# A change to a kernel

A Trainium2 kernel in raw Bass. Each change is traced through the code before it is run; then its result is given, and at the end why.

## The inputs

From the reference program:

~~~python
kernel_name = 'mk_cond_seq_d2_seqx_r2_cb07d2'
~~~

The reference program's inputs, by name, type and shape:

~~~text
x: float32 [32, 128, 512]
cond_2048: float32 [32, 1024]
mask_BxS_ik0: int32 [32, 128]
mask_BxSx1_fk1: float32 [32, 128, 1]
L0_cond_norm_scale: float32 [512]
L0_cond_norm_bias: float32 [512]
L0_cond_Wq: float32 [512, 512]
L0_cond_bq: float32 [512]
L0_cond_Wk: float32 [512, 512]
L0_cond_bk: float32 [512]
L0_cond_Wv: float32 [512, 512]
L0_cond_bv: float32 [512]
L0_cond_film_emb_W: float32 [1024, 1024]
L0_cond_film_emb_b: float32 [1024]
L0_cond_film_norm_scale: float32 [512]
L0_cond_film_norm_bias: float32 [512]
L0_cond_film_out_W: float32 [512, 512]
L0_cond_film_out_b: float32 [512]
L1_cond_ln_w: float32 [512]
L1_cond_ln_b: float32 [512]
L1_cond_Wq: float32 [512, 512]
L1_cond_bq: float32 [512]
L1_cond_Wk: float32 [512, 512]
L1_cond_bk: float32 [512]
L1_cond_Wv: float32 [512, 512]
L1_cond_bv: float32 [512]
L1_cond_W_emb: float32 [1024, 1024]
L1_cond_b_emb: float32 [1024]
L1_cond_ln2_w: float32 [512]
L1_cond_ln2_b: float32 [512]
L1_cond_W_out: float32 [512, 512]
L1_cond_b_out: float32 [512]
~~~

## The kernel

This version passes the check below. Parts that the changes do not touch are left out, as marked.

~~~python
from contextlib import ExitStack
import concourse.bass as bass
from concourse import mybir
F32 = mybir.dt.float32
F32R = mybir.dt.float32r
I32 = mybir.dt.int32
ALU = mybir.AluOpType
ACT = mybir.ActivationFunctionType
AX = mybir.AxisListType
P = 128
VECTORS = ["norm_scale", "norm_bias", "bk", "film_scale", "film_bias", "film_b"]
MATS = ["k", "v", "q", "o"]
EPS = 1e-5
BIG = 2.0 ** 127
HUGE = 3.0e38
def build_blocks(nc, x, cond, mask0, mask1, weights, film_w, vec_rows, bias_rows, out):
    B, T, D = x.shape
    E = cond.shape[1]
    C = D // P
    EC = E // P
    NT = 2 * B
    PAIR = 2 * T
    Q = P // 32
    HEAD = [D // 16, D // 8]
    NSTEP = NT
    VROWS = vec_rows.shape[0] // 2
# ... lines 27 to 33 left out
    with ctx:
        def sb(name, shape, dt=F32):
            return ctx.enter_context(nc.sbuf_tensor(name, shape, dt))
        def sem(name):
            return ctx.enter_context(nc.semaphore(name))
        X = sb("X", [P, B, D])
        WH = [sb(f"WH_{m}", [P, C, D], F32R) for m in MATS]
        WL = [sb(f"WL_{m}", [P, C, D], F32R) for m in MATS]
        STAGE = sb("STAGE", [P, C, D])
        XN = sb("XN", [P, 2, D])
        XS = sb("XS", [P, Q, 2, C, 32])
        XT = sb("XT", [P, Q, 2, C, 32])
        QS = sb("QS", [P, Q, 2, C, 32])
        QT = sb("QT", [P, Q, 2, C, 32])
# ... lines 48 to 50 left out
        SK = sb("SK", [P, 2, 4, T])
        KT = sb("KT", [P, Q, 2, 4, 32])
        EK = sb("EK", [P, Q, 2, 2, 2, 32])
        SQ = sb("SQ", [P, D])
        VV = sb("VV", [P, 3, D])
        EQ = sb("EQ", [P, D])
        ATT = sb("ATT", [P, 2, 2 * (P + Q)])
        YN = sb("YN", [P, D])
        Z = sb("Z", [P, D])
# ... lines 60 to 64 left out
        ident = sb("ident", [P, P])
        VALID = [sb(f"VALID{l}", [P, B]) for l in range(2)]
        CT = sb("CT", [P, EC, B])
        G = sb("G", [P, C, B])
        U = sb("U", [P, C, B])
        FA = [sb(f"FA{l}", [P, C, B]) for l in range(2)]
        FC = [sb(f"FC{l}", [P, C, B]) for l in range(2)]
        VC = sb("VC", [P, 2 * VROWS])
        FOLD = sb("FOLD", [P, B])
        half = sb("half", [P, 1])
        RING = 8
        BNX, BNY = sb("BNX", [P, 6]), sb("BNY", [P, 6])
        MVX = sb("MVX", [P, RING, 2])
        RSX = sb("RSX", [P, RING])
        VEX = sb("VEX", [P, 1])
        NBX = sb("NBX", [P, RING])
        MVY = sb("MVY", [P, 2])
        RSY = sb("RSY", [P, 1])
# ... lines 83 to 90 stand in the diff
        RQ = sb("RQ", [P, 16])
        XD = nc.dram_tensor("x_turned", [2, P, Q, 2 * C * 32], F32, kind="Internal").ap()
        KD = nc.dram_tensor("k_turned", [2, P, Q, 2 * C * 32], F32, kind="Internal").ap()
        QD = nc.dram_tensor("qy_turned", [2, P, Q, 2, C * 32], F32, kind="Internal").ap()
        ones = EK[:, 0, :, :, :, :].rearrange("p a t c n -> p (a t c n)")[:, 0:P]
        VR = H[0:2 * VROWS, 0:P]
        COND = XS[0:B, :, :, :, :].rearrange("b q t c n -> b (q t c n)")
        CTH = [Z[0:B, :], EQ[0:B, :]]
        ROWS = QS[0:B, :, :, :, :].rearrange("b q h c n -> b (q h c n)")
        MI = ROWS[:, 0:T].bitcast(I32)
        MF = ROWS[:, T:2 * T]
        MT = ROWS[:, 2 * T:3 * T]
        XF1 = QT[:, 0:2, :, :, :].rearrange("p a h c n -> p a (h c n)")
        STAGES = [STAGE, X[:, 8:12, :], X[:, 12:16, :]] + [STAGE] * 5
# ... lines 105 to 107 left out
        PS = ctx.enter_context(nc.psum_tensor("PS", [P, 8, 512], F32))
        B_K, B_V, B_Q, B_XK, B_O, B_TY, B_Y = 0, 1, 2, 3, 4, 5, 6
        B_ATT = B_XK
# ... lines 111 to 117 stand in the diff
        ld_vec, ld_mask, ld_cond = sem("ld_vec"), sem("ld_mask"), sem("ld_cond")
        ld_bias = [sem(f"ld_bias{n}") for n in range(6)]
        ld_mb = [sem(f"ld_mb{n}") for n in range(2)]
        st_out = sem("st_out")
        pool_const, pool_x, pool_y = sem("pool_const"), sem("pool_x"), sem("pool_y")
        pool_own, pool_bo = sem("pool_own"), sem("pool_bo")
        pool_mb, pool_q = sem("pool_mb"), sem("pool_q")
        pe_vec, pe_cond, pe_valid, pe_count = sem("pe_vec"), sem("pe_cond"), sem("pe_valid"), sem("pe_count")
        pe_k, pe_v, pe_q, pe_o = sem("pe_k"), sem("pe_v"), sem("pe_q"), sem("pe_o")
        pe_tq, pe_ty, pe_a = sem("pe_tq"), sem("pe_ty"), sem("pe_a")
        pe_att, pe_y, pe_film = sem("pe_att"), sem("pe_y"), sem("pe_film")
        pe_fold, act_cp = sem("pe_fold"), sem("act_cp")
        act_cond, act_w = sem("act_cond"), sem("act_w")
        act_ek, act_eq, act_z, act_t = sem("act_ek"), sem("act_eq"), sem("act_z"), sem("act_t")
        act_v, act_hh, act_xf, act_xh = sem("act_v"), sem("act_hh"), sem("act_xf"), sem("act_xh")
        dve_v, dve_q, pool_xl = sem("dve_v"), sem("dve_q"), sem("pool_xl")
        dve_vec, dve_cond, dve_mask = sem("dve_vec"), sem("dve_cond"), sem("dve_mask")
        dve_qm, dve_stat = sem("dve_qm"), sem("dve_stat")
        dve_ka, dve_kt, dve_zero = sem("dve_ka"), sem("dve_kt"), sem("dve_zero")
        st_xd, st_kd = [sem(f"st_xd{n}") for n in range(2)], [sem(f"st_kd{n}") for n in range(2)]
        ld_ek = [sem(f"ld_ek{n}") for n in range(2)]
        dve_xn, dve_xl, dve_x = sem("dve_xn"), sem("dve_xl"), sem("dve_x")
# ... lines 140 to 142 left out
        dve_mask_rows, dve_valid = sem("dve_mask_rows"), sem("dve_valid")
        dve_h, dve_hl, dve_film, dve_own = sem("dve_h"), sem("dve_hl"), sem("dve_film"), sem("dve_own")
        dve_re, pool_kn, pool_hl = sem("dve_re"), sem("pool_kn"), sem("pool_hl")
# ... lines 146 to 153 left out
        FILM_SLOTS = [2, 3, 9, 13, 17, 21]
        FIRST = 2
# ... lines 156 to 170 left out
        def x_pair_at(s):
            g = (s + 3) // 2
            return [g] if s % 2 == 1 and FIRST <= g < NT // 2 else []
# ... lines 174 to 177 left out
        LOW_ON_DVE = [range(C), range(C), [1, 2, 3], [0, 2], [0, 2, 3], range(C), [0, 2], [0, 2]]
# ... lines 179 to 181 left out
        SLOTS = range(NT - 1)
# ... lines 183 to 193 left out
        def bank_ty(o):
            return B_ATT if o == t2 else B_K if o == t0 else B_TY
        def hl_of(o):
            return XL[0][:, 0:2, :].rearrange("p c n -> p (c n)") if o in (t0, t2) else HL[:, :]
# ... lines 198 to 204 stand in the diff
            elif o == t0:
                eng.wait_ge(dve_xs, NT - 2 * FIRST)
            else:
                eng.wait_ge(dve_hl, o - t0)
        def wait_hh_free(eng, o):
            if o == t0:
                eng.wait_ge(pe_q, t0 + 1)
# ... lines 212 to 221 stand in the diff
            for c in chunks:
                wait_weights(eng, w, c)
                eng.wait_ge(act_w, C * w + c + 1)
                eng.tensor_tensor(WL[w % 4][:, c, :], STAGES[w][:, c, :], WH[w % 4][:, c, :].bitcast(F32),
                                  ALU.subtract).then_inc(low_w[w][c], 1)
        def load_second(eng, w, chunks=range(C)):
            src = weights[1][w % 4].rearrange("(c p) n -> p c n", p=P)
            for c in chunks:
# ... lines 230 to 235 stand in the diff
            dst = MB[g % 2][:, :].bitcast(I32) if l == 0 else MB[g % 2][:, :]
            eng.dma_start(dst, src.partition_broadcast(P)).then_inc(ld_mb[g % 2], 16)
        block = ctx.enter_context(nc.Block())
        @block.sync
        def _(eng):
            def load_x(n):
                a, k = XLOADS[n]
# ... lines 243 to 249 stand in the diff
                dst = FILM0[:, r, a:a + k] if l == 0 else FILM1[:, r, :]
                if half == 0:
                    eng.wait_ge(pe_film, n)
                eng.dma_start(dst, film_w[l].rearrange("(k p) n -> p k n", p=P)[:, r, a:a + k]).then_inc(ld_film[n], 16)
            def wait_split(w):
                for c in range(C):
                    eng.wait_ge(low_w[w][c], 1)
# ... lines 257 to 259 left out
            def write_x(g):
                eng.wait_ge(dve_xs, 2 * (g - FIRST) + 2)
                eng.dma_start(XD[g % 2], XS[:, :, :, :, :].rearrange("p q t c n -> p q (t c n)")).then_inc(st_xd[g % 2], 16)
            def read_x(g):
                eng.wait_ge(st_xd[g % 2], 16 * ((g - FIRST) // 2 + 1))
                eng.wait_ge(act_xf, 2 * g)
                src = XD[g % 2].rearrange("(q f) a r -> a f q r", q=Q)
                for fq in range(Q):
                    eng.dma_start(XT[32 * fq:32 * fq + 32, :, :, :, :].rearrange("p q t c n -> p q (t c n)"), src[fq])\
                       .then_inc(ld_xt[g % 2], 16)
            def write_qy(s):
                eng.wait_ge(dve_qs, s)
                if s >= 3:
                    eng.wait_ge(dve_ys, s - 2)
                n = 2 if s >= 3 else 1
                eng.dma_start(QD[s % 2, :, :, 0:n, :], QS[:, :, 0:n, :, :].rearrange("p q h c n -> p q (h c n)"))\
                   .then_inc(st_qd[s % 2], 16)
            def read_qy(s):
# ... lines 278 to 285 left out
                src = QD[s % 2, :, :, 0:n, :].rearrange("(q f) a h r -> a f q (h r)", q=Q)
# ... lines 287 to 289 left out
            def write_keys(g):
                eng.wait_ge(dve_kt, 2 * g + 2)
                eng.dma_start(KD[g % 2], KT[:, :, :, :, :].rearrange("p q h a n -> p q (h a n)")).then_inc(st_kd[g % 2], 16)
            def place_keys(g):
                eng.wait_ge(st_kd[g % 2], 16 * (g // 2 + 1))
                if g > 0:
                    eng.wait_ge(pe_att, 2 * g)
                src = KD[g % 2].rearrange("(f t) a r -> a t f r", f=Q)
# ... lines 298 to 309 stand in the diff
            for r in range(3):
                eng.dma_start(BB[:, r, :], bias_rows[r:r + 1].partition_broadcast(P)).then_inc(ld_bias[r], 16)
# ... lines 312 to 319 stand in the diff
                if s == B - 1:
                    load_second_bias(2, pool_bo)
# ... lines 322 to 332 stand in the diff
                    load_second(eng, 5, [1, 0, 2, 3])
                read_qy(s)
                if s == B - 1:
# ... lines 336 to 342 stand in the diff
                        load_second(eng, 6)
                    place_keys(s // 2)
                if s == B - 1:
                    load_second_bias(1, dve_q)
# ... lines 347 to 378 stand in the diff
                        if s == FILM_SLOTS[n] - 4 + 2 * h:
                            load_film(n, h)
                if s == FILM_SLOTS[-1]:
                    eng.wait_ge(pe_film, 6)
# ... lines 383 to 389 left out
        def _(eng):
            eng.memset(ident[:, :], 0.0).then_inc(pool_own, 1)
# ... lines 392 to 435 left out
            def queries(i):
                w = HEAD[i // B]
                eng.wait_ge(dve_qm, i + 1)
                sq = SQ[:, :].rearrange("p (h n) -> p h n", n=w)
                eng.tensor_tensor(sq, sq, QM[:, 0:D // w].unsqueeze(2).to_broadcast([P, D // w, w]), ALU.subtract)\
                   .then_inc(pool_q, 1)
            def x_low(m):
                g, p = divmod(m, 2)
                eng.wait_ge(act_xh, m + 1)
                eng.wait_ge(pe_q, 2 * g - 2)
                dst = slice(2 * p, 2 * p + 2)
                eng.tensor_tensor(XL[g % 2][:, dst, :], XF0[:, :, :], XH[g % 2][:, dst, :].bitcast(F32),
                                  ALU.subtract).then_inc(pool_xl, 1)
            def normalise_keys(i):
                eng.wait_ge(dve_re, i + 1)
                sk = SK[:, i % 2, :, :]
                eng.tensor_tensor(sk, sk, RE[:, :].unsqueeze(2).to_broadcast([P, 4, T]), ALU.mult).then_inc(pool_kn, 1)
            def h_low(o):
                eng.wait_ge(act_hh, o + 1)
                eng.wait_ge(dve_h, o + 1)
                eng.tensor_tensor(hl_of(o), h_of(o), hh_of(o).bitcast(F32), ALU.subtract).then_inc(pool_hl, 1)
            def mask_of_keys(g):
                eng.wait_ge(ld_mb[g % 2], 16 * (g // 2 + 1))
                mb = MB[g % 2][:, :]
                if g < B // 2:
                    ins = eng.tensor_scalar(mb, mb.bitcast(I32), 1.0, -BIG, ALU.is_equal, ALU.mult)
                else:
                    ins = eng.tensor_scalar(mb, mb, 1.0, 1.0e6, ALU.subtract, ALU.mult)
                ins.then_inc(pool_mb, 1)
            root_x(0)
            root_x(1)
            mask_of_keys(0)
# ... lines 468 to 474 stand in the diff
                    split_low(eng, 6, low_on_pool(6))
                    x_low(s + 2)
                    normalise_keys(s)
# ... lines 478 to 481 left out
                if s == B + 1:
# ... lines 483 to 485 left out
                    root_x(s + 5)
                    mask_of_keys((s + 1) // 2)
                    queries(s)
# ... lines 489 to 526 stand in the diff
            root_y(t0)
            queries(t2)
            root_y(t1)
            root_y(t2)
# ... lines 531 to 536 stand in the diff
            eng.dma_start(MF, mask1).then_inc(ld_mask, 16)
            load_mask(eng, 1)
            def split_high(w, chunks=range(C)):
                if w in LAST_USE:
                    eng.wait_ge(LAST_USE[w], B)
                for c in chunks:
                    wait_weights(eng, w, c)
# ... lines 544 to 555 stand in the diff
                y = y_of(o)
                eng.activation(y, y, ACT.Identity, bias=NBY[:, :], scale=RSY[:, :]).then_inc(act_yn, 1)
            def exp_q(j):
                if j < LAST_Q:
                    wait_placed(eng, j + 1)
                    src = QT[:, :, 0, :, :].rearrange("p q c n -> p c q n")
                else:
                    eng.wait_ge(pe_tq, j - LAST_Q + 1)
                    src = PS[:, B_K if j == t1 else B_V, :].rearrange("p (c q n) -> p c q n", c=C, q=Q)
                eng.wait_ge(pe_y, j)
                eng.activation(EQ[:, :].rearrange("p (c q n) -> p c q n", c=C, q=Q), src, ACT.Exp).then_inc(act_eq, 1)
            def film(o):
# ... lines 568 to 589 left out
            def values(i):
                l, b = divmod(i, B)
                eng.wait_ge(dve_v, i + 1)
                eng.wait_ge(dve_mask, 1)
                v = VV[:, i % 3, :]
                eng.activation(v, v, ACT.Copy, scale=VALID[l][:, b:b + 1]).then_inc(act_v, 1)
            def heads(j):
                eng.wait_ge(pe_att, j + 1)
                eng.wait_ge(pe_y, j)
                eng.activation(ATT[:, :, Q:Q + 2 * P], PS[:, B_ATT, :].rearrange("p (b n) -> p b n", b=2), ACT.Copy)\
                   .then_inc(act_att, 1)
            def conditioning_sums(n):
                k = FILM_STEPS[n][2]
                eng.wait_ge(pe_film, n + 1)
                eng.wait_ge(pe_fold, n)
                eng.wait_ge(dve_h, max(FILM_SLOTS[n] - 3, 0))
                eng.activation(Z[:, 0:k], PS[:, B_TY, 0:k], ACT.Copy).then_inc(act_cp, 1)
            def h_high(o):
                eng.wait_ge(dve_h, o + 1)
                wait_hh_free(eng, o)
                eng.activation(hh_of(o), h_of(o), ACT.Copy).then_inc(act_hh, 1)
            def x_turned(m):
                g, p = divmod(m, 2)
                l = g // (B // 2)
                if g < FIRST:
# ... lines 615 to 621 stand in the diff
                for cc in range(2):
                    if g < FIRST:
                        src = PS[:, B_X[p], cc * PAIR:(cc + 1) * PAIR].rearrange("p (t q n) -> p t q n", t=2, q=Q)
                    else:
                        src = XT[:, :, :, 2 * p + cc, :].rearrange("p q t n -> p t q n")
                    f = eng.activation(xf[:, cc, :].rearrange("p (t q n) -> p t q n", t=2, q=Q), src, ACT.Identity,
                                       bias=vec(l, "norm_bias", 2 * p + cc, 1),
                                       scale=vec(l, "norm_scale", 2 * p + cc, 1))
# ... lines 630 to 634 left out
            def norm_x(n):
                g, t = divmod(n, 2)
                eng.wait_ge(pool_x, n + 1)
                if g == FIRST:
                    eng.wait_ge(pe_a, 2 * FIRST)
                else:
                    eng.wait_ge(dve_xs, n - 2 * FIRST - 1)
# ... lines 642 to 656 stand in the diff
                    film(o)
                    norm_y(s - 3)
                    exp_q(j)
# ... lines 660 to 691 left out
                if s == B + 2:
# ... lines 693 to 696 left out
                    x_turned(m)
                    exp_k(i)
                    exp_q(j)
# ... lines 700 to 747 stand in the diff
            exp_q(t0)
            heads(t0)
            h_high(LAST_Y - 1)
# ... lines 751 to 764 left out
        def _(eng):
            def bank(b, a=0, n=512):
                return PS[:, b, a:a + n]
            def split_product(dst, left, right, fresh=None):
                for c in range(C):
# ... lines 770 to 774 left out
                    for a, b in ((0, 0), (0, 1), (1, 0)):
                        mm = eng.matmul(dst, left[a](c), right[b](c), start=(c == 0 and a + b == 0),
                                        stop=(c == C - 1 and a == 1))
                return mm
            def keys(i):
                g, p = divmod(i, 2)
                l = i // B
# ... lines 782 to 792 stand in the diff
                    ws = [lambda c: WH[0][:, c, f:f + P], lambda c: WL[0][:, c, f:f + P]]
                    dst = bank(bank_k(i), cc * PAIR, PAIR)
                    mm = split_product(dst, ws, xs, fresh=(4 * l if i % B == 0 and cc == 0 else None))
                mm.then_inc(pe_k, 1)
# ... lines 797 to 801 left out
            def values(i):
                eng.wait_ge(dve_v, i)
                project_x(i, 1, bank(B_V), pe_v)
            def queries(i):
                eng.wait_ge(dve_q, i)
                project_x(i, 2, bank(B_Q), pe_q)
# ... lines 808 to 845 left out
            def mix(j):
# ... lines 847 to 853 left out
                W = P + Q
# ... lines 855 to 857 left out
                mm.then_inc(pe_y, 1)
            def output(o):
# ... lines 860 to 864 left out
                else:
                    eng.wait_ge(dve_hl, o - LAST_Y + 1)
                    if o == t9:
                        eng.wait_ge(dve_q, NT)
# ... lines 869 to 871 left out
                ws = [lambda c: WH[3][:, c, :], lambda c: WL[3][:, c, :]]
# ... lines 873 to 883 stand in the diff
            def conditioning(n):
                l, a, k = FILM_STEPS[n]
                eng.wait_ge(ld_film[n], 16 if l == 0 else 32)
# ... lines 887 to 892 stand in the diff
                    mm = eng.matmul(PS[g * B:(g + 1) * B, B_TY, 0:k], CT[:, c, :], w[:, c, :],
                                    start=(c < 4), stop=(c >= EC - 4), tile_position=(0, g * B))
                mm.then_inc(pe_film, 1)
            def conditioning_fold(n):
                eng.wait_ge(act_cp, n + 1)
                if n > 0:
                    eng.wait_ge(dve_film, n)
                for c in range(FILM_STEPS[n][2] // P):
                    mm = eng.matmul(bank(B_TY, c * B, B), Z[:, c * P:c * P + P], FOLD[:, :], start=True, stop=True)
                mm.then_inc(pe_fold, 1)
            eng.wait_ge(pool_const, 4)
# ... lines 904 to 934 stand in the diff
                    output(o)
                    attention(j)
# ... lines 937 to 948 stand in the diff
            turn_queries(t1)
            queries(t2)
# ... lines 951 to 965 left out
        def _(eng):
            own = [0]
            def then(ins):
                own[0] += 1
                ins.then_inc(dve_own, 1)
                eng.wait_ge(dve_own, own[0])
            def stat_x(n):
# ... lines 973 to 977 left out
                then(eng.bn_stats(BNX[:, :], X[:, n % B, :]))
                if n >= RING:
# ... lines 980 to 997 stand in the diff
                if t == 0 and g > FIRST:
                    eng.wait_ge(st_xd[(g - 1) % 2], 16 * ((g - 1 - FIRST) // 2 + 1))
                eng.transpose(XS[:, :, t, :, :].rearrange("p q c n -> p c q n"),
                              XN[:, t, :].rearrange("p (c q n) -> p c q n", c=C, q=Q)).then_inc(dve_xs, 1)
            def turn_queries(i):
                eng.wait_ge(pool_q, i + 1)
                if i >= 1:
                    wait_written(eng, i)
                eng.transpose(QS[:, :, 0, :, :].rearrange("p q c n -> p c q n"),
                              SQ[:, :].rearrange("p (c q n) -> p c q n", c=C, q=Q)).then_inc(dve_qs, 1)
            def turn_y(o):
                eng.wait_ge(act_yn, o + 1)
                eng.transpose(QS[:, :, 1, :, :].rearrange("p q c n -> p c q n"),
                              YN[:, :].rearrange("p (c q n) -> p c q n", c=C, q=Q)).then_inc(dve_ys, 1)
            def x_low(m):
# ... lines 1013 to 1018 left out
                eng.tensor_tensor(XL[g % 2][:, dst, :], xf, XH[g % 2][:, dst, :].bitcast(F32),
                                  ALU.subtract).then_inc(dve_xl, 1)
            def keys(i):
# ... lines 1022 to 1028 left out
                then(eng.tensor_tensor(sk.rearrange("p (t c) n -> p c t n", t=2),
                                       PS[:, bank_k(i), :].rearrange("p (c t n) -> p c t n", c=2, t=2), mb, ALU.add))
# ... lines 1031 to 1041 stand in the diff
                eng.wait_ge(pool_kn, i + 1)
                if p == 0 and g > 0:
# ... lines 1044 to 1046 left out
            def queries(i):
# ... lines 1048 to 1054 left out
                eng.tensor_tensor(SQ[:, :], PS[:, B_Q, :], BB[:, 1, :], ALU.add).then_inc(dve_q, 1)
# ... lines 1056 to 1096 left out
            def h_mul(o):
                eng.wait_ge(act_t, o + 1)
                h = h_of(o)
                eng.scalar_tensor_tensor(out=h, in0=h, scalar=1.0, in1=z_of(o),
                                         op0=ALU.add, op1=ALU.mult).then_inc(dve_h, 1)
# ... lines 1102 to 1106 left out
            def add_x(o):
                eng.wait_ge(pe_o, o + 1)
                b = o % B
                eng.wait_ge(pool_bo, o + 1)
                eng.tensor_tensor(X[:, b, :], PS[:, bank_out(o), :], X[:, b, :], ALU.add).then_inc(dve_x, 1)
# ... lines 1112 to 1137 left out
            def start_masks():
                eng.wait_ge(ld_mask, 32)
# ... lines 1140 to 1147 stand in the diff
                    half_c = COND[:, n * D:n * D + D]
                    ins = eng.scalar_tensor_tensor(out=half_c, in0=CTH[n], scalar=1.0, in1=half_c,
                                                   op0=ALU.add, op1=ALU.mult)
                ins.then_inc(dve_cond, 1)
# ... lines 1152 to 1177 stand in the diff
            values(0)
            start_valid()
            norm_x(2)
# ... lines 1181 to 1193 stand in the diff
            queries(1)
            stat_x(4)
# ... lines 1196 to 1203 left out
            stat_x(6)
            stat_x(7)
# ... lines 1206 to 1212 stand in the diff
                    mixed(s - 3)
                    h_mul(o)
# ... lines 1215 to 1227 left out
                if s == B + 1:
# ... lines 1229 to 1234 left out
                    values(i)
                    stat_x(s + 5)
# ... lines 1237 to 1251 stand in the diff
                    h_mul(o)
# ... lines 1253 to 1259 stand in the diff
                    split_low(eng, 4, LOW_ON_DVE[4])
                if s == B + 4:
                    split_low(eng, 7, LOW_ON_DVE[7])
                values(i)
# ... lines 1264 to 1271 stand in the diff
                    key_sums(n)
# ... lines 1273 to 1284 stand in the diff
            h_mul(LAST_Y - 1)
            values(t2)
# ... lines 1287 to 1337 left out
~~~

## The check

Each version is built for the chip and then run in the instruction-level simulator with its race detector on. The run must end, and the outputs must be finite and agree with the reference within bounds. A version can fail by a data race, a semaphore race, a deadlock, NaN or inf, wrong values, a read of memory that it has not written, or a refusal by the build. The simulator fills memory that was never written with NaN and refuses most reads of bytes that still belong to an earlier tile. The race detector takes semaphore waits and drains, with what follows from them, as order. Queue order serves between TensorE's matmuls and transposes, except in the row-tile case below; on another engine it does not order a compute instruction's write after an earlier compute instruction's read, whatever the distance. It also counts as data races, when nothing orders them, two engines on one PSUM bank and 32-partition quadrant, reads included; two matmuls from different row tiles of one tiling mode into one bank and quadrant; and two Pool instructions in which different Q7 cores both read or both write the same 16 partitions, the cores being counted from each operand's start partition. A wait on an engine's compute instruction covers its earlier compute instructions. Most reads of SBUF or PSUM bytes last written under another tensor's name are refused, padding included.

## Change 1, to the kernel above

~~~diff
--- before.py
+++ after.py
@@ -83,8 +83,8 @@
         VEY = sb("VEY", [P, 1])
         KM = sb("KM", [P, 2, 2])
         KB = sb("KB", [P, 2, 2])
-        KN = sb("KN", [P, 2, 2])
-        SE = sb("SE", [P, 4])
+        KN = sb("KN", [P, 2, 2, 2])
+        SE = sb("SE", [P, 2, 4])
         RE = sb("RE", [P, 4])
         NBY = sb("NBY", [P, 1])
         QM = sb("QM", [P, D // min(HEAD)])
@@ -111,7 +111,7 @@
         B_X = [B_XK, B_Y]
         XLOADS = [(0, 1), (1, 1), (2, 2), (4, 4), (8, 4), (12, 4)] + [(n, 2) for n in range(16, B, 2)]
         ld_x = [sem(f"ld_x{n}") for n in range(len(XLOADS))]
-        ld_w = [sem(f"ld_w{n}") for n in range(4)]
+        ld_w = [sem(f"ld_w{n}") for n in range(1, 4)]
         ld_wc = [sem(f"ld_wc{c}") for c in range(C)]
         low_w = [[sem(f"low_w{n}_{c}") for c in range(C)] for n in range(8)]
         ld_film = [sem(f"ld_film{n}") for n in range(6)]
@@ -198,7 +198,7 @@
         def hh_of(o):
             return XH[0][:, 0:2, :].rearrange("p c n -> p (c n)") if o in (t0, t2) else HH[:, :]
         def bank_k(i):
-            return B_TY if i == B + 1 else B_K
+            return B_TY if i in (1, B + 1) else B_K
         def wait_h_free(eng, o):
             if o <= t9:
                 eng.wait_ge(pool_hl, o)
@@ -212,10 +212,12 @@
             else:
                 eng.wait_ge(pe_o, o - 1 if o in (t1, t2) else o)
         def wait_weights(eng, w, c):
-            if w >= 4:
-                eng.wait_ge(ld_wc[c], 16 * (w - 3))
+            if w == 0:
+                eng.wait_ge(ld_wc[c], 16)
+            elif w >= 4:
+                eng.wait_ge(ld_wc[c], 16 * (w - 2))
             elif c == 0:
-                eng.wait_ge(ld_w[w], 16)
+                eng.wait_ge(ld_w[w - 1], 16)
         def low_on_pool(w):
             return [c for c in range(C) if c not in LOW_ON_DVE[w]]
         def split_low(eng, w, chunks):
@@ -230,6 +232,10 @@
                 if w > 4:
                     eng.wait_ge(low_w[w - 1][c], 1)
                 eng.dma_start(STAGE[:, c, :], src[:, c, :]).then_inc(ld_wc[c], 16)
+        def load_first(eng, chunks):
+            src = weights[0][0].rearrange("(c p) n -> p c n", p=P)
+            for c in chunks:
+                eng.dma_start(STAGES[0][:, c, :], src[:, c, :]).then_inc(ld_wc[c], 16)
         def load_mask(eng, g):
             l, r = divmod(g, B // 2)
             src = (mask0, mask1)[l].rearrange("(g t) n -> g (t n)", t=2)[r:r + 1]
@@ -243,7 +249,7 @@
                 eng.dma_start(X[:, a:a + k, :], x[a:a + k].rearrange("b t d -> t b d")).then_inc(ld_x[n], 16)
             def load_w(w):
                 src = weights[0][w].rearrange("(c p) n -> p c n", p=P)
-                eng.dma_start(STAGES[w][:, :, :], src).then_inc(ld_w[w], 16)
+                eng.dma_start(STAGES[w][:, :, :], src).then_inc(ld_w[w - 1], 16)
             def load_film(n, half=None):
                 l, a, k = FILM_STEPS[n]
                 r = slice(0, EC) if half is None else slice(half * EC // 2, (half + 1) * EC // 2)
@@ -298,12 +304,16 @@
                 for tq in range(Q):
                     eng.dma_start(EK[32 * tq:32 * tq + 32, :, :, :, :, :].rearrange("p f h t c n -> p f (h t c n)"), src[tq])\
                        .then_inc(ld_ek[g % 2], 16)
+            def masks_at(s):
+                if s % 2 == 0 and s + 2 < NT:
+                    eng.wait_ge(dve_ka, s)
+                    load_mask(eng, s // 2 + 1)
             def store(b):
                 eng.wait_ge(dve_x, B + b + 1)
                 eng.dma_start(out[b], X[:, b, :]).then_inc(st_out, 16)
             load_x(0)
             load_x(1)
-            load_w(0)
+            load_first(eng, [0, 1])
             load_w(1)
             load_w(2)
             load_x(2)
@@ -312,8 +322,35 @@
             load_film(0)
             load_x(3)
             load_film(1)
-            for s in range(1, NT - 1):
-                pairs = x_pair_at(s) if s > 1 else []
+            write_qy(1)
+            write_keys(0)
+            read_qy(1)
+            place_keys(0)
+            write_qy(2)
+            write_x(2)
+            read_qy(2)
+            read_x(2)
+            wait_split(1)
+            load_x(4)
+            wait_split(0)
+            load_w(3)
+            masks_at(2)
+            write_x(3)
+            write_qy(3)
+            write_keys(1)
+            read_qy(3)
+            place_keys(1)
+            read_x(3)
+            wait_split(2)
+            load_x(5)
+            write_qy(4)
+            read_qy(4)
+            masks_at(4)
+            eng.wait_ge(pe_film, 2)
+            wait_split(3)
+            load_x(6)
+            for s in range(5, NT - 1):
+                pairs = x_pair_at(s)
                 if s != B + 1:
                     for g in pairs:
                         write_x(g)
@@ -322,11 +359,7 @@
                 if s == B + 1:
                     write_keys(s // 2)
                 write_qy(s)
-                if s == 2:
-                    write_x(FIRST)
-                if s <= 3 and s % 2 == 1:
-                    write_keys(s // 2)
-                if 3 < s < B - 1 or s > B + 1:
+                if s != B - 1 and s != B + 1:
                     for g in pairs:
                         read_x(g)
                 if s == B - 1:
@@ -336,7 +369,7 @@
                     for g in pairs:
                         read_x(g)
                 if s % 2 == 1:
-                    if s > 3 and s != B + 1:
+                    if s != B + 1:
                         write_keys(s // 2)
                     if s == B - 1:
                         load_second_bias(0, dve_v)
@@ -347,32 +380,17 @@
                 if s == NT - 2:
                     write_keys(NT // 2 - 1)
                     place_keys(NT // 2 - 1)
-                if s == 2:
-                    read_x(FIRST)
-                    wait_split(1)
-                    load_x(4)
-                    wait_split(0)
-                    load_w(3)
-                if s == 3:
-                    read_x(FIRST + 1)
-                    wait_split(2)
-                    load_x(5)
                 if s == B + 1:
                     for g in pairs:
                         write_x(g)
                         read_x(g)
-                if s % 2 == 0 and s + 2 < NT:
-                    eng.wait_ge(dve_ka, s)
-                    load_mask(eng, s // 2 + 1)
+                masks_at(s)
                 if s == B + 2:
                     load_second(eng, 7)
                 if s >= B + 6 and s % 2 == 0:
                     store(s - B - 6)
                     store(s - B - 5)
-                if s == 4:
-                    eng.wait_ge(pe_film, 2)
-                    wait_split(3)
-                if 4 <= s < 20 and s % 2 == 0:
+                if 4 < s < 20 and s % 2 == 0:
                     load_x(4 + s // 2)
                 for n in range(2, 6):
                     for h in range(2):
@@ -468,7 +486,37 @@
             split_low(eng, 2, low_on_pool(2))
             root_x(2)
             root_x(3)
-            for s in SLOTS:
+            normalise_keys(0)
+            add_bo(0)
+            queries(0)
+            normalise_keys(1)
+            mask_of_keys(1)
+            add_bo(1)
+            queries(1)
+            root_x(4)
+            root_x(5)
+            normalise_keys(2)
+            add_bo(2)
+            root_x(6)
+            root_x(7)
+            queries(2)
+            add_bo(3)
+            root_y(0)
+            x_low(4)
+            normalise_keys(3)
+            x_low(5)
+            root_x(8)
+            mask_of_keys(2)
+            queries(3)
+            split_low(eng, 3, low_on_pool(3))
+            add_bo(4)
+            root_y(1)
+            h_low(0)
+            x_low(6)
+            normalise_keys(4)
+            root_x(9)
+            queries(4)
+            for s in SLOTS[5:]:
                 if s == B:
                     root_y(s - 3)
                     h_low(s - 4)
@@ -489,38 +537,23 @@
                     add_bo(s - 1)
                     add_bo(s)
                     continue
-                if s > 2:
-                    add_bo(s)
-                if s >= 3:
-                    root_y(s - 3)
+                add_bo(s)
+                root_y(s - 3)
                 if s == B - 1:
                     split_low(eng, 4, low_on_pool(4))
                 if s == B + 4:
                     split_low(eng, 7, low_on_pool(7))
-                if s >= 4:
-                    h_low(s - 4)
-                if 3 <= s < NSTEP - 2:
-                    x_low(4 if s == 3 else s + 2)
+                h_low(s - 4)
+                if s < NSTEP - 2:
+                    x_low(s + 2)
                 normalise_keys(s)
-                if s == 3:
-                    x_low(5)
-                if s == 1:
-                    mask_of_keys(1)
-                if s <= 2:
-                    add_bo(s)
                 for n in stats_at(s):
-                    if s > 1:
-                        root_x(n)
-                if s > 2 and s % 2 == 1:
+                    root_x(n)
+                if s % 2 == 1:
                     mask_of_keys((s + 1) // 2)
                 for n in keys_at(s):
                     normalise_keys(n)
                 queries(s)
-                if s == 1:
-                    root_x(4)
-                    root_x(5)
-                if s == 3:
-                    split_low(eng, 3, low_on_pool(3))
             add_bo(t2)
             root_y(t9)
             h_low(LAST_Y - 1)
@@ -531,6 +564,7 @@
         @block.scalar
         def _(eng):
             eng.dma_start(VR, vec_rows).then_inc(ld_vec, 16)
+            load_first(eng, [2, 3])
             load_mask(eng, 0)
             eng.dma_start(COND, cond).then_inc(ld_cond, 16)
             eng.dma_start(MI, mask0).then_inc(ld_mask, 16)
@@ -544,12 +578,13 @@
                     eng.activation(WH[w % 4][:, c, :], STAGES[w][:, c, :], ACT.Copy).then_inc(act_w, 1)
             def exp_k(i):
                 eng.wait_ge(dve_ka, i + 1)
+                eng.wait_ge(dve_re, max(i - 1, 0))
                 p = i % 2
                 for t in range(2):
                     for cc in range(2):
                         a = 2 * t + cc
-                        e = eng.activation(SK[:, p, a, :], SK[:, p, a, :], ACT.Exp, bias=KN[:, t, cc:cc + 1],
-                                           accum_out=SE[:, a:a + 1])
+                        e = eng.activation(SK[:, p, a, :], SK[:, p, a, :], ACT.Exp, bias=KN[:, p, t, cc:cc + 1],
+                                           accum_out=SE[:, p, a:a + 1])
                 e.then_inc(act_ek, 1)
             def norm_y(o):
                 eng.wait_ge(pool_y, o + 1)
@@ -615,7 +650,7 @@
                     eng.wait_ge(pe_a, m + 1)
                 elif p == 0:
                     eng.wait_ge(ld_xt[g % 2], placed_x(g))
-                if m == 0:
+                if g == 0 and p == 0:
                     eng.wait_ge(dve_vec, 1)
                 wait_x_low(eng, m - 1 if m <= 2 * FIRST else m)
                 xf = XF1 if m in (1, 3) else XF0[:, :, :]
@@ -642,15 +677,56 @@
                 r = n % RING
                 eng.activation(XN[:, t, :], X[:, n % B, :], ACT.Identity, bias=NBX[:, r:r + 1],
                                scale=RSX[:, r:r + 1]).then_inc(act_xn, 1)
+            def cond_tanh():
+                eng.wait_ge(ld_cond, 16)
+                for n in range(2):
+                    eng.activation(CTH[n], COND[:, n * D:n * D + D], ACT.Tanh, scale=0.5).then_inc(act_cond, 1)
+            split_high(0, [0])
+            split_high(0, [1])
             x_turned(0)
             x_turned(1)
-            split_high(0)
-            split_high(1)
-            eng.wait_ge(ld_cond, 16)
-            for n in range(2):
-                eng.activation(CTH[n], COND[:, n * D:n * D + D], ACT.Tanh, scale=0.5).then_inc(act_cond, 1)
-            split_high(2)
-            for s in SLOTS:
+            split_high(0, [2])
+            split_high(0, [3])
+            split_high(1, [0, 1])
+            split_high(1, [2, 3])
+            cond_tanh()
+            split_high(2, [0, 1])
+            split_high(2, [2, 3])
+            exp_k(0)
+            exp_k(1)
+            x_turned(2)
+            x_turned(3)
+            values(0)
+            values(1)
+            norm_x(4)
+            conditioning_sums(0)
+            exp_k(2)
+            norm_x(5)
+            exp_q(0)
+            heads(0)
+            values(2)
+            norm_x(6)
+            norm_x(7)
+            norm_y(0)
+            x_turned(4)
+            conditioning_sums(1)
+            exp_k(3)
+            x_turned(5)
+            exp_q(1)
+            heads(1)
+            values(3)
+            split_high(3, [0, 1])
+            split_high(3, [2, 3])
+            norm_x(8)
+            film(0)
+            norm_y(1)
+            x_turned(6)
+            h_high(0)
+            exp_k(4)
+            exp_q(2)
+            heads(2)
+            values(4)
+            for s in SLOTS[5:]:
                 i, j, o, m = s, s - 2, s - 4, s + 2
                 if s == B - 1:
                     norm_x(s + 4)
@@ -700,48 +776,21 @@
                     heads(j)
                     values(i)
                     continue
-                if s == 3:
-                    norm_x(6)
-                    norm_x(7)
                 for n in norm_at(s):
                     norm_x(n)
-                if 0 <= o:
-                    film(o)
-                if s >= 3:
-                    norm_y(s - 3)
-                if s == 1:
-                    exp_k(1)
-                    values(0)
-                if s == 2:
-                    norm_x(4)
-                    conditioning_sums(0)
-                    exp_k(2)
-                    norm_x(5)
-                if s == 3:
-                    x_turned(4)
-                if s > 3 and m < NSTEP:
+                film(o)
+                norm_y(s - 3)
+                if m < NSTEP:
                     x_turned(m)
-                if 0 <= o:
-                    h_high(o)
-                if s >= 3 and s in FILM_SLOTS:
+                h_high(o)
+                if s in FILM_SLOTS:
                     conditioning_sums(FILM_SLOTS.index(s))
-                if s == 0 or s >= 3:
-                    exp_k(i)
-                if s == 0:
-                    x_turned(2)
-                    x_turned(3)
-                if s == 3:
-                    x_turned(5)
-                if 0 <= j:
-                    exp_q(j)
+                exp_k(i)
+                exp_q(j)
                 for n in keys_at(s):
                     exp_k(n)
-                if 0 <= j:
-                    heads(j)
-                if s > 0:
-                    values(i)
-                if s == 3:
-                    split_high(3)
+                heads(j)
+                values(i)
                 if s == B + 3:
                     split_high(7)
             film(LAST_Y - 1)
@@ -782,11 +831,13 @@
                 if i > 0:
                     eng.wait_ge(act_xh, 2 * g + 2)
                     wait_x_low(eng, 2 * g + 2)
-                if i == B + 1:
+                if i == 1:
+                    eng.wait_ge(dve_vec, 1)
+                elif i == B + 1:
                     eng.wait_ge(act_cp, len(FILM_SLOTS))
                     eng.wait_ge(dve_film, len(FILM_SLOTS))
                 else:
-                    eng.wait_ge(dve_ka, i)
+                    eng.wait_ge(dve_ka, i - 1 if i in (2, B + 2) else i)
                 xs = [lambda c: XH[g % 2][:, c, :], lambda c: XL[g % 2][:, c, :]]
                 for cc in range(2):
                     f = (2 * p + cc) * P
@@ -873,11 +924,12 @@
                 split_product(bank(bank_out(o)), hs, ws, fresh=(4 * l + 3 if o % B == 0 else None)).then_inc(pe_o, 1)
             def turn_x(m):
                 g, p = divmod(m, 2)
-                eng.wait_ge(dve_xn, m + 1)
                 if m >= 2:
                     eng.wait_ge(act_xf, m - 1)
-                for cc in range(2):
-                    for t in range(2):
+                for t in range(2):
+                    if p == 0:
+                        eng.wait_ge(dve_xn, m + t + 1)
+                    for cc in range(2):
                         f = (2 * p + cc) * P
                         mm = eng.transpose(bank(B_X[p], cc * PAIR + t * T, T), XN[:, t, f:f + P], ident[:, :])
                 mm.then_inc(pe_a, 1)
@@ -887,6 +939,8 @@
                 eng.wait_ge(dve_cond, 2)
                 if n > 0:
                     eng.wait_ge(dve_film, n)
+                else:
+                    eng.wait_ge(dve_ka, 2)
                 w = FILM0[:, :, a:a + k] if l == 0 else FILM1
                 for c in range(EC):
                     g = c % 4
@@ -904,31 +958,55 @@
             eng.wait_ge(ld_vec, 16)
             n = 2 * VROWS
             eng.transpose(bank(B_TY, 0, n), VR, ident[0:n, 0:n]).then_inc(pe_vec, 1)
+            def count():
+                eng.wait_ge(dve_valid, 1)
+                eng.matmul(bank(B_O, (EC + 2) * B, B), ones, VALID[0][:, :], start=True, stop=True).then_inc(pe_count, 1)
+            def turn_cond():
+                eng.wait_ge(dve_cond, 1)
+                for k in range(EC):
+                    mm = eng.transpose(bank(B_O, k * B, B), COND[:, k * P:k * P + P], ident[0:B, 0:B])
+                mm.then_inc(pe_cond, 1)
+            def turn_valid():
+                eng.wait_ge(dve_mask_rows, 1)
+                for l in range(2):
+                    mm = eng.transpose(bank(B_O, (EC + l) * B, B), MT if l == 0 else MF, ident[0:B, 0:B])
+                mm.then_inc(pe_valid, 1)
             turn_x(0)
             turn_x(1)
-            for s in SLOTS:
+            keys(0)
+            keys(1)
+            turn_valid()
+            values(0)
+            queries(0)
+            turn_x(2)
+            turn_x(3)
+            values(1)
+            count()
+            turn_cond()
+            queries(1)
+            keys(2)
+            values(2)
+            conditioning(0)
+            queries(2)
+            conditioning_fold(0)
+            attention(0)
+            mix(0)
+            keys(3)
+            values(3)
+            conditioning(1)
+            queries(3)
+            conditioning_fold(1)
+            attention(1)
+            mix(1)
+            for s in SLOTS[4:]:
                 i, j, o = s, s - 2, s - 4
                 if s != B + 1:
                     keys(i)
                 if s == B:
                     keys(B + 1)
-                if s == 1:
-                    turn_x(2)
-                    turn_x(3)
-                    eng.wait_ge(dve_valid, 1)
-                    eng.matmul(bank(B_O, 0, B), ones, VALID[0][:, :], start=True, stop=True).then_inc(pe_count, 1)
-                    eng.wait_ge(dve_cond, 1)
-                    for k in range(EC):
-                        mm = eng.transpose(bank(B_TY, k * B, B), COND[:, k * P:k * P + P], ident[0:B, 0:B])
-                    mm.then_inc(pe_cond, 1)
                 values(i)
                 if s in FILM_SLOTS:
                     conditioning(FILM_SLOTS.index(s))
-                if s == 0:
-                    eng.wait_ge(dve_mask_rows, 1)
-                    for l in range(2):
-                        mm = eng.transpose(bank(B_TY, (EC + l) * B, B), MT if l == 0 else MF, ident[0:B, 0:B])
-                    mm.then_inc(pe_valid, 1)
                 for n in keys_at(s):
                     keys(n)
                 if s == B:
@@ -937,12 +1015,10 @@
                 queries(i)
                 if s in FILM_SLOTS:
                     conditioning_fold(FILM_SLOTS.index(s))
-                if 0 <= j and s != B:
+                if s != B:
                     attention(j)
-                if 0 <= o and s != B:
                     output(o)
-                if 0 <= j:
-                    mix(j)
+                mix(j)
             attention(t0)
             values(t2)
             mix(t0)
@@ -980,18 +1056,13 @@
                     eng.wait_ge(pool_x, n - RING + 1)
                 eng.bn_aggr(MVX[:, n % RING, :], BNX[:, :]).then_inc(dve_stat, 1)
                 eng.wait_ge(dve_stat, n + 1)
-            def norm_x(m):
-                g, p = divmod(m, 2)
-                eng.wait_ge(pool_x, 2 * g + 2)
+            def norm_x(n):
+                g, t = divmod(n, 2)
+                eng.wait_ge(pool_x, n + 1)
                 if g > 0:
-                    eng.wait_ge(pe_a, m - 1)
-                for t in range(2):
-                    n = 2 * g + t
-                    r = n % RING
-                    f = slice(2 * p * P, 2 * (p + 1) * P)
-                    ins = eng.tensor_scalar(XN[:, t, f], X[:, n % B, f], MVX[:, r, 0:1],
-                                            RSX[:, r:r + 1], ALU.subtract, ALU.mult)
-                ins.then_inc(dve_xn, 1)
+                    eng.wait_ge(pe_a, 2)
+                eng.tensor_scalar(XN[:, t, :], X[:, n % B, :], MVX[:, n % RING, 0:1], RSX[:, n % RING:n % RING + 1],
+                                  ALU.subtract, ALU.mult).then_inc(dve_xn, 1)
             def turn_x(n):
                 g, t = divmod(n, 2)
                 eng.wait_ge(act_xn, n - 2 * FIRST + 1)
@@ -1031,11 +1102,12 @@
                 then(eng.tensor_reduce(KM[:, :, :].rearrange("p t c -> p (t c)"), sk, AX.X, ALU.max))
                 bk = vec(l, "bk", 2 * p, 2).unsqueeze(1).to_broadcast([P, 2, 2])
                 then(eng.tensor_tensor(KB[:, :, :], KM[:, :, :], bk, ALU.add))
-                eng.tensor_tensor(KN[:, :, :], bk, KB[:, :, :], ALU.subtract).then_inc(dve_ka, 1)
+                eng.wait_ge(act_ek, max(i - 1, 0))
+                eng.tensor_tensor(KN[:, p, :, :], bk, KB[:, :, :], ALU.subtract).then_inc(dve_ka, 1)
             def key_sums(i):
                 eng.wait_ge(act_ek, i + 1)
                 eng.wait_ge(pool_kn, i)
-                eng.reciprocal(RE[:, :], SE[:, :]).then_inc(dve_re, 1)
+                eng.reciprocal(RE[:, :], SE[:, i % 2, :]).then_inc(dve_re, 1)
             def turn_keys(i):
                 g, p = divmod(i, 2)
                 sk = SK[:, p, :, :]
@@ -1140,8 +1212,8 @@
                 eng.tensor_scalar(MT, MI, 1.0, None, ALU.not_equal).then_inc(dve_mask_rows, 1)
             def start_valid():
                 eng.wait_ge(pe_valid, 1)
-                eng.tensor_copy(VALID[1][:, :], PS[:, B_TY, (EC + 1) * B:(EC + 2) * B])
-                eng.tensor_copy(VALID[0][:, :], PS[:, B_TY, EC * B:(EC + 1) * B]).then_inc(dve_valid, 1)
+                eng.tensor_copy(VALID[1][:, :], PS[:, B_O, (EC + 1) * B:(EC + 2) * B])
+                eng.tensor_copy(VALID[0][:, :], PS[:, B_O, EC * B:(EC + 1) * B]).then_inc(dve_valid, 1)
             def start_cond():
                 eng.wait_ge(act_cond, 2)
                 for n in range(2):
@@ -1152,26 +1224,33 @@
             def start_count():
                 eng.wait_ge(pe_count, 1)
                 u = U[:, 0, :]
-                then(eng.tensor_scalar(u, PS[:, B_O, 0:B], 0.0, HUGE, ALU.is_equal, ALU.mult))
+                then(eng.tensor_scalar(u, PS[:, B_O, (EC + 2) * B:(EC + 3) * B], 0.0, HUGE, ALU.is_equal, ALU.mult))
                 then(eng.tensor_scalar(u, u, HUGE, 0.0, ALU.mult, ALU.mult))
                 eng.wait_ge(dve_valid, 1)
                 eng.tensor_tensor(VALID[0][:, :], VALID[0][:, :], u, ALU.add).then_inc(dve_mask, 1)
+            def start_cond_turned():
                 eng.wait_ge(pe_cond, 1)
-                eng.tensor_scalar(CT[:, :, :], PS[:, B_TY, 0:EC * B].rearrange("p (k b) -> p k b", k=EC), 0.5, None,
+                eng.tensor_scalar(CT[:, :, :], PS[:, B_O, 0:EC * B].rearrange("p (k b) -> p k b", k=EC), 0.5, None,
                                   ALU.mult).then_inc(dve_cond, 1)
+            def start_vectors():
+                eng.wait_ge(pe_vec, 1)
+                eng.tensor_copy(VC[:, :], PS[:, B_TY, 0:2 * VROWS]).then_inc(dve_vec, 1)
             start()
             stat_x(0)
+            start_vectors()
             stat_x(1)
-            eng.wait_ge(pe_vec, 1)
-            eng.tensor_copy(VC[:, :], PS[:, B_TY, 0:2 * VROWS]).then_inc(dve_vec, 1)
             norm_x(0)
             norm_x(1)
+            split_low(eng, 0, [0])
+            split_low(eng, 0, [1])
             x_low(0)
             x_low(1)
-            split_low(eng, 0, range(C))
+            split_low(eng, 0, [2])
+            split_low(eng, 0, [3])
             start_masks()
+            keys(0)
             split_low(eng, 1, LOW_ON_DVE[1])
-            keys(0)
+            keys(1)
             split_low(eng, 2, LOW_ON_DVE[2])
             stat_x(2)
             stat_x(3)
@@ -1181,13 +1260,13 @@
             norm_x(3)
             start_cond()
             key_sums(0)
-            keys(1)
             turn_keys(0)
             queries(0)
             x_low(2)
             x_low(3)
             key_sums(1)
             start_count()
+            start_cond_turned()
             values(1)
             turn_keys(1)
             turn_queries(0)
@@ -1206,7 +1285,31 @@
             conditioning(0)
             queries(2)
             turn_keys(2)
-            for s in SLOTS[3:]:
+            mixed(0)
+            turn_x(6)
+            turn_x(7)
+            turn_queries(2)
+            keys(3)
+            turn_y(0)
+            values(3)
+            stat_x(8)
+            key_sums(3)
+            turn_keys(3)
+            queries(3)
+            conditioning(1)
+            split_low(eng, 3, LOW_ON_DVE[3])
+            mixed(1)
+            turn_x(8)
+            turn_queries(3)
+            keys(4)
+            h_mul(0)
+            turn_y(1)
+            values(4)
+            stat_x(9)
+            key_sums(4)
+            queries(4)
+            turn_keys(4)
+            for s in SLOTS[5:]:
                 i, j, o = s, s - 2, s - 4
                 if s == B:
                     add_x(s - 5)
@@ -1237,15 +1340,11 @@
                     turn_x(s + 4)
                     queries(i)
                     continue
-                if s >= 5:
-                    add_x(s - 5)
+                add_x(s - 5)
                 mixed(s - 3)
                 if j == B:
                     second_ones()
-                if s == 3:
-                    turn_x(6)
-                    turn_x(7)
-                if 3 < s < NT - 4 and s != B + 2:
+                if s < NT - 4 and s != B + 2:
                     turn_x(s + 4)
                 turn_queries(s - 1)
                 if s == B + 2:
@@ -1253,7 +1352,7 @@
                 keys(i)
                 if s == B + 2:
                     turn_x(s + 4)
-                elif 0 <= o:
+                else:
                     h_mul(o)
                 turn_y(s - 3)
                 if s == B - 1:
@@ -1264,8 +1363,6 @@
                 for n in stats_at(s):
                     stat_x(n)
                 key_sums(i)
-                if s == 3:
-                    turn_keys(i)
                 for n in keys_at(s):
                     keys(n)
                     turn_keys(i)
@@ -1273,12 +1370,10 @@
                 queries(i)
                 if s in FILM_SLOTS:
                     conditioning(FILM_SLOTS.index(s))
-                if 3 < s < NT - 2:
+                if s < NT - 2:
                     turn_keys(i)
                 if s == B - 1:
                     split_low(eng, 5, LOW_ON_DVE[5])
-                if s == 3:
-                    split_low(eng, 3, LOW_ON_DVE[3])
             turn_keys(t2)
             add_x(t9 - 2)
             mixed(t9)
~~~

### Trace

**Step 1. Hunks in order.**
- KN and SE each gain a parity axis.
- `ld_w` covers weights 1 to 3 only. Weight 0 moves to `ld_wc[c]` through `load_first`, chunks 0,1 from sync and 2,3 from scalar.
- `bank_k(1)` becomes B_TY. `wait_weights` counts are shifted.
- The sync, Pool, Activation, PE and DVE loops have their first slots written out, and the loops now start at 5 (PE at 4).
- `exp_k` gains a wait on `dve_re` and uses parity operands.
- The ACT order becomes `split_high(0,[0])`, `[1]`, `x_turned(0)`, `x_turned(1)`, then the rest.
- PE `keys(i)`: `dve_vec` wait for i=1, and `i - 1` for i=2 and B+2. `turn_x` waits per t. `conditioning(0)` waits `dve_ka` 2.
- Count, cond and valid transposes all go to bank B_O: columns 0..EC\*B, (EC..EC+2)\*B and (EC+2)\*B onward.
- DVE `norm_x` goes per whole tile. KN is guarded by `act_ek`. `start_count` is split in two, with `start_cond_turned` as the second part.

**Step 2. Sizes.** `XLOADS` runs to index 13 = (30,2), and `tile_position=(0, g * B)` for four g fits B = 32. CTH holds two halves of D = 512, so EC = 8. B_O columns are cond 0..255, valid 256..319, count 320..351. All fit in 512, and no columns overlap.

**Step 3. Weight 0 loads.** Chunk c of weight 0 increments `ld_wc[c]` to 16. Weight 4 is then waited at 16\*(4-2) = 32, weight 5 at 48, weight 7 at 80. Each `load_second` adds 16 per chunk, so the counts agree. Could loads 0 and 4 share one semaphore in flight? Weight 4 goes into STAGE much later, after weight 0 has been split (`wait_split(0)` stands on sync), so the semaphore value is unambiguous. `ld_w[w - 1]` matches for 1..3.

**Step 4. KN and SE.** `exp_k(2)` writes SE[:,0], which `key_sums(0)` reads. The wait `max(i - 1, 0)` = 1 on `dve_re` covers it. `keys(2)` writes KN[:,0], read by `exp_k(0)`; `act_ek` 1 covers that. For i=0 and 1 the waits are zero and nothing is outstanding. At i=33 the waits are 32, again the i-2 user. The reused KB is covered by the `dve_own` wait after the KM reduction of the next call. Operand shapes: `KN[:, p, t, cc:cc + 1]` is [P,1] and `SE[:, p, a:a + 1]` is [P,1], both legal.

**Step 5. Bank of keys(1).** B_TY first holds the turned vectors. `start_vectors` reads them and increments `dve_vec`; PE `keys(1)` waits for 1. `keys(2)` writes B_K, last read by DVE `keys(0)`, and `dve_ka` 1 suffices. `conditioning(0)` writes B_TY and waits `dve_ka` 2, after the read in `keys(1)`. For i = B+2 the last B_K reader is `keys(B)`, giving `dve_ka` B+1 = i-1. All closed.

**Step 6. XH before keys(0).** Activation now issues two weight chunks before `x_turned(0)`. `if i > 0` leaves the waits of `keys(0)` inside `split_product`, whose deciding lines 770 to 774 are left out. This remains undetermined and carries no verdict.

**Step 7. norm_x and turn_x.** `norm_x(0)` and `norm_x(1)` give `dve_xn` 1, 2. `turn_x(0)` waits m+t+1 = 1, then 2. `norm_x(2)` waits `pe_a` 2, after both turns of the first pair. `turn_x(2)` waits 3, then 4, and `turn_x(3)` follows in the same queue behind those waits. Closed.

**Step 8. Shared B_O, first part.** PE `turn_valid` writes columns 256..319 and increments `pe_valid`. DVE `start_valid` waits for it and copies twice, the second copy incrementing `dve_valid`. PE `count` begins with `eng.wait_ge(dve_valid, 1)`, so the two copies have finished before PE touches the bank again. Between `turn_valid` and `count`, PE runs `values(0)`, `queries(0)`, `turn_x(2)`, `turn_x(3)` and `values(1)`, which use B_V, B_Q and the B_X banks (3 and 6). This pair is safe.

**Step 9. Shared B_O, second part.** PE next runs
`eng.matmul(bank(B_O, (EC + 2) * B, B), ones, ...).then_inc(pe_count, 1)`
and directly after it `turn_cond()`, whose only wait is `eng.wait_ge(dve_cond, 1)` before eight transposes into `bank(B_O, k * B, B)`. DVE `start_count` runs
`eng.wait_ge(pe_count, 1)` then `tensor_scalar(u, PS[:, B_O, (EC + 2) * B:(EC + 3) * B], ...)`.
Is there an order between that read and the transposes?

From read to transposes: `dve_cond` reaches 1 in `start_cond`, which DVE issues before `key_sums(0)`, `turn_keys(0)`, `queries(0)` and `start_count`. It says nothing about the later read.

From transposes to read: DVE needs a wait on `pe_cond` or on a later PE instruction before `start_count`. `queries(0)` needs only PE's query product 0, which is earlier on PE. `x_low(2)` and `x_low(3)` depend on `x_turned`, which waits `pe_a`, also earlier. `key_sums(1)` needs `act_ek` 2, from `keys(1)`. The wait on `pe_cond` stands in `start_cond_turned`, after `start_count`. Neither direction is ordered.

The columns are disjoint, 320..351 against 0..255, but the Trainium skill's page "PSUM — Partial Sum Buffer" says a TensorE write and a VectorE read on one bank and quadrant collide even at disjoint columns. The count matmul uses `ones` of 128 columns and the transposes of `COND[:, k * P:k * P + P]` write 128 partitions, while the DVE reads all 128. All four quadrants are shared. Before the change the count was in B_O and the cond transposes in B_TY, so this pair had separate banks.

**Step 10. Is the point reached?** DVE `norm_x(2)` and `norm_x(3)` wait only for `pe_a` 2 and Pool's roots. PE `turn_valid` needs the mask rows, given by `start_masks`. `values(1)` needs `dve_v` 1, from `values(0)` issued before `start_valid`. ACT `exp_k(0)` and `exp_k(1)` wait `dve_ka` 1 and 2, both early on DVE. Pool `normalise_keys(0)` follows `key_sums(0)`. In the printed lines no cycle stands before `start_count`.

**Step 11. Remaining places.** COND in XS is read by `turn_cond` before DVE `turn_x(4)` overwrites XS, behind `pe_cond` in `start_cond_turned`. The masks sit in QS until `pe_valid`, ahead of `turn_queries(0)`. On sync, `masks_at(2)` and `masks_at(4)` keep the old slots.

**Step 12. Weighing.** The one printed fault is the `start_count` read of B_O beside `turn_cond`'s writes to B_O. It is unordered on every schedule and comes early. The race detector counts it as a data race whatever the columns. The unseen lines of step 6 could add another fault. The forecast is a data race as a PSUM bank conflict.

Verdict before the run: it fails with a data race (chance of passing: 5 in 100).

### Result

The version failed with a data race.

~~~text
PsumBankConflict: PSUM bank conflict (core 0): DVE READ(PS) and the earlier PE WRITE(PS) both use PSUM bank 4, partitions 0-31, and nothing orders them: the earlier instruction is PE instruction #112 and engine DVE is only synchronized with PE instructions through #104.
Prior Instruction I-6090 :  PE Matmult out=[dt.float32@PS_set+2272:[[4096, 128], [1, 32]]] in=[dt.float32@ident_set:[[128, 32], [1, 32]], dt.float32@XS_set+896:[[1024, 32], [1, 128]]] start_tensor_calc=True stop_tensor_calc=True is_transpose=True tile_size=(32, 128) tile_position=(0, 0)  update:S[pe_cond]++1
Current Instruction I-12445 : DVE TensorScalarPtr wait:S[pe_count]>=1 out=[dt.float32@U_set:[[128, 128], [1, 32]]] in=[dt.float32@PS_set+2368:[[4096, 128], [1, 32]], 0, 300000000000000000000000000000000000000] op0=AluOpType.is_equal reverse0=False op1=AluOpType.mult reverse1=False apply_transpose=False is_tensor_scalar_addr=False is_scalar_tensor_tensor=False is_tensor_tensor_scan=False negate_second_output=False  update:S[dve_own]++1
~~~

## Trying a fix

Step 9 of the trace found this fault. The prior instruction, PE #112 with `pe_cond`, is the last transpose of `turn_cond` into bank 4; the current one is the count read in `start_count`. Its wait on `pe_count` carries DVE only through PE #104.

~~~diff
--- before.py
+++ after.py
@@ -1266,6 +1266,6 @@
             x_low(3)
             key_sums(1)
+            start_cond_turned()
             start_count()
-            start_cond_turned()
             values(1)
             turn_keys(1)
~~~

`start_cond_turned` now waits for `pe_cond` before either late read of B_O, so all eight transposes and the earlier count matmul precede both. `turn_cond` needs only `dve_cond` 1 from the earlier `start_cond`, so no cycle arises. The columns stay disjoint and their values remain. `dve_mask` still follows before `values(1)` on DVE. The remaining risk is a later fault hidden so far, in the unrolled slots or the left-out lines. Chance of passing: 82 in 100.

The patched version passed the check.

The run confirms that waiting for `pe_cond` before both late reads of B_O removes the conflict without a deadlock; the patched version was not run on a chip. The swap cures the fault and keeps the shared bank. The count read, and with it `dve_mask`, which Activation's `values(0)` awaits, now comes after all eight transposes. In place of the swap, with `start_count` still ahead of `start_cond_turned`, `turn_cond` could wait for `dve_mask` 1; that was not run. Together with the swap this wait would deadlock, because `start_cond_turned` would wait for `pe_cond` ahead of the `start_count` that raises `dve_mask`.

## Why change 1 failed

The deciding rule comes from the check's statement and the PSUM skill page: two engines on one bank and quadrant collide even at disjoint columns, so one of the two accesses must be ordered after the other. In the kernel before, the cond transposes went to B_TY, so the count had its own bank.

A chip would be exposed too: the PSUM page measures TensorE writes beside VectorE reads raising `PSUM_COLLISION` and mostly giving the reader wrong data. Whether the two overlap in time in this kernel is not run.

The trace in hindsight. The forecast was right, by the true cause. Step 9 decided it: it tested both directions and found no order in either. Steps 2, 3, 5 and 7 hold in their recounted numbers: columns 256, 320 and 352 as limits, `ld_wc` 32, 48 and 80, `dve_ka` B+1 for i = B+2, and `pe_a` 2.

Step 6 rested on left-out lines and a guess that the waits of `keys(0)` lie inside `split_product`. Step 9's word on `x_low` and step 11's on `turn_x(4)` also lean on lines left out. Two wordings are wrong without touching the verdict. Step 1 names count, cond and valid in another order than their column ranges, which step 2 gives rightly. Step 9 takes `act_ek` 2 from `keys(1)`, but `exp_k(1)` on Activation raises it, after waiting for the `dve_ka` 2 of `keys(1)`. The patched version leaves those lines alone, so its pass settles step 6's doubt for the check only.

To carry over. When small transposes or sums are gathered into one PSUM bank at disjoint columns, pair each engine's read with every write of the other engine into that bank and quadrant, and look for an order between the two in one direction or the other.
